# A change to a kernel

A Trainium2 kernel in Tile for eight cores. Each change is traced through the code before it is run; then its result is given, and at the end why.

## The inputs

From the reference program:

~~~python
kernel_name = 'mk_vit_tower_postln_d1_tok_img1024_r4_ba3360'
~~~

The reference program's inputs, by name, type and shape, before any split over the cores:

~~~text
x: bfloat16 [32, 3, 96, 96]
L0_tok_W: bfloat16 [256, 768]
L0_tok_b: bfloat16 [256]
L0_attn_bv_q: bfloat16 [16, 16]
L0_attn_bv_k: bfloat16 [16, 16]
L0_attn_bv_v: bfloat16 [16, 16]
L0_ffn_gate_w: bfloat16 [8, 256]
L0_ffn_gate_b: bfloat16 [8]
L0_ffn_w1: bfloat16 [8, 256, 352]
L0_ffn_b1: bfloat16 [8, 352]
L0_ffn_w3: bfloat16 [8, 256, 352]
L0_ffn_b3: bfloat16 [8, 352]
L0_ffn_w2: bfloat16 [8, 352, 256]
L0_ffn_b2: bfloat16 [8, 256]
L0_ffn_sw1: bfloat16 [256, 352]
L0_ffn_sb1: bfloat16 [352]
L0_ffn_sw3: bfloat16 [256, 352]
L0_ffn_sb3: bfloat16 [352]
L0_ffn_sw2: bfloat16 [352, 256]
L0_ffn_sb2: bfloat16 [256]
~~~

## The kernel

This version passes the check below.

~~~python
import numpy as np
import ml_dtypes
import concourse.bass as bass
import concourse.tile as tile
from concourse import mybir
from concourse.libnrt import (
    PhysicalAddress,
    get_dma_mask_from_physical,
    logical_to_physical_core_id,
)
F32 = mybir.dt.float32
BF = mybir.dt.bfloat16
ACT = mybir.ActivationFunctionType
OP = mybir.AluOpType
AX = mybir.AxisListType
NT = 144
NE, H, D = 8, 352, 256
NG = 9
EPS = 1e-5
def input_shard_spec():
    return {"x": (("core_a", "core_b", "hbm"), None, None, None)}
def _consts():
    c = np.zeros((128, 166), np.float32)
    c[:, :128] = np.eye(128)
    k = np.arange(128) % 64
    q = np.arange(36)
    c[:, 128:164] = (k[:, None] <= q[None, :]) & (k[:, None] < 36)
    par = (np.arange(128) // 16) % 2
    c[:, 164] = par == 0
    c[:, 165] = par == 1
    return c.astype(ml_dtypes.bfloat16)
def kernel(tc, ins, outs):
    nc = tc.nc
    ET = mybir.EngineType
    whole = lambda t: t[tuple(slice(None) for _ in t.shape)]
    ins = {k: whole(t) for k, t in ins.items()}
    out = whole(outs[0])
    with (
        tc.sbuf_pool(name="sb", bufs=1) as sb,
        tc.psum_pool(name="ps", bufs=1) as ps,
        tc.manual_schedule(engines={ET.PE, ET.Activation, ET.DVE, ET.Pool, ET.SP}),
    ):
        body(tc, nc, ins, out, sb, ps)
def body(tc, nc, ins, out, sb, ps):
    x = ins["x"]
    PE, V, S, G, SP = nc.tensor, nc.vector, nc.scalar, nc.gpsimd, nc.sync
    cst_d = nc.inline_tensor(_consts(), name="cst_table")
    cst = sb.tile([128, 166], BF, name="cst")
    wn = sb.tile([128, 2, 768], BF, name="wn")
    er = sb.tile([3, 256], BF, name="er")
    svr = sb.tile([128, 256], BF, name="svr")
    xs = sb.tile([72, 1536], BF, name="xs")
    SP.dma_start(out=xs[:], in_=x.rearrange("b c (h p) w -> (b c h) (p w)", p=16))
    S.dma_start(out=wn[:], in_=ins["L0_tok_W"].rearrange("(k p) d -> p k d", p=128))
    G.dma_start(out=cst[:], in_=cst_d[:, :])
    dum = sb.tile([128, 1], F32, name="dum")
    V.memset(dum[:], 0.0)
    S.activation(dum[:], dum[:], ACT.Silu)
    S.dma_start(out=er[0:1, :], in_=ins["L0_tok_b"].unsqueeze(0))
    S.dma_start(out=er[1:2, :], in_=ins["L0_attn_bv_q"].rearrange("h d -> (h d)").unsqueeze(0))
    S.dma_start(out=er[2:3, :], in_=ins["L0_attn_bv_k"].rearrange("h d -> (h d)").unsqueeze(0))
    S.dma_start(out=svr[:], in_=ins["L0_attn_bv_v"].rearrange("h d -> (h d)").partition_broadcast(128))
    sw1 = sb.tile([128, 2, H], BF, name="sw1")
    sw3 = sb.tile([128, 2, H], BF, name="sw3")
    sw2 = sb.tile([128, 3, D], BF, name="sw2")
    w1a = sb.tile([128, 2, NE, H], BF, name="w1a")
    w3a = sb.tile([128, 2, NE, H], BF, name="w3a")
    w2a = sb.tile([128, NE, 3, D], BF, name="w2a")
    SP.dma_start(out=sw1[:], in_=ins["L0_ffn_sw1"].rearrange("(k p) h -> p k h", p=128))
    SP.dma_start(out=sw3[:], in_=ins["L0_ffn_sw3"].rearrange("(k p) h -> p k h", p=128))
    for i in range(4):
        e0, e1 = 2 * i, 2 * i + 2
        for k in range(2):
            for t, nm in ((w1a, "L0_ffn_w1"), (w3a, "L0_ffn_w3")):
                SP.dma_start(out=t[:, k, e0:e1, :],
                             in_=ins[nm][e0:e1, k * 128:(k + 1) * 128, :].rearrange("e p h -> p e h"))
        if i == 0:
            SP.dma_start(out=sw2[:, 0:2, :], in_=ins["L0_ffn_sw2"][0:256, :].rearrange("(c p) d -> p c d", p=128))
            SP.dma_start(out=sw2[0:96, 2, :], in_=ins["L0_ffn_sw2"][256:352, :])
        for e in range(e0, e1):
            SP.dma_start(out=w2a[:, e, 0:2, :], in_=ins["L0_ffn_w2"][e, 0:256, :].rearrange("(c p) d -> p c d", p=128))
        SP.dma_start(out=w2a[0:96, e0:e1, 2, :], in_=ins["L0_ffn_w2"][e0:e1, 256:352, :].rearrange("e p d -> p e d"))
    gw = sb.tile([8, 256], BF, name="gw")
    br = sb.tile([9, 2, H], BF, name="br")
    gbr = sb.tile([128, 8], BF, name="gbr")
    b2r = sb.tile([9, 256], BF, name="b2r")
    wz = sb.tile([128, 512], BF, name="wz")
    V.memset(wz[:], 0.0)
    pT = sb.tile([128, 2, 3, 4, 64], BF, name="pT")
    V.memset(pT[:], 0.0)
    ones = sb.tile([1, 128], BF, name="ones")
    V.memset(ones[:], 1.0)
    kT = sb.tile([128, 2, 4, 64], F32, name="kT")
    V.memset(kT[:, :, :, 36:64], 0.0)
    ident = cst[:, 0:128]
    parm = cst[:, 164:166]
    identf = sb.tile([128, 128], F32, name="identf")
    V.tensor_copy(identf[:], ident)
    maskf = sb.tile([128, 36], F32, name="maskf")
    V.tensor_copy(maskf[:], cst[:, 128:164])
    G.dma_start(out=gw[:], in_=ins["L0_ffn_gate_w"][:, :])
    G.dma_start(out=br[0:8, 0, :], in_=ins["L0_ffn_b1"][:, :])
    G.dma_start(out=br[0:8, 1, :], in_=ins["L0_ffn_b3"][:, :])
    G.dma_start(out=br[8:9, 0, :], in_=ins["L0_ffn_sb1"].unsqueeze(0))
    G.dma_start(out=br[8:9, 1, :], in_=ins["L0_ffn_sb3"].unsqueeze(0))
    G.dma_start(out=gbr[:], in_=ins["L0_ffn_gate_b"].partition_broadcast(128))
    G.dma_start(out=b2r[0:8, :], in_=ins["L0_ffn_b2"][:, :])
    G.dma_start(out=b2r[8:9, :], in_=ins["L0_ffn_sb2"].unsqueeze(0))
    epst = sb.tile([128, 1], F32, name="epst")
    G.memset(epst[:], EPS)
    nhalf = sb.tile([128, 1], F32, name="nhalf")
    G.memset(nhalf[:], -0.5)
    every = [sb.tile([72, 8, 256], BF, name=f"every{p}") for p in range(2)]
    for p in range(2):
        G.memset(every[p][:], 0.0)
    xfT = sb.tile([128, 2, 2, 128], F32, name="xfT")
    rw = sb.tile([128, 2, 9], BF, name="rw")
    G.memset(rw[:], 1.0)
    zt = [sb.tile([128, 3, NT], BF, name=f"zt{i}") for i in range(NG)]
    for i in range(NG):
        G.memset(zt[i][96:128, 2, :], 0.0)
    def spin(n, tag):
        warm = ps.tile([128, 512], F32, name="warm", tag=tag, bufs=4 if tag == "A" else 1)
        for i in range(n):
            PE.matmul(warm[:], wz[:, 0:128], wz[:], start=True, stop=True)
    spin(9, "R1")
    xr = sb.tile([72, 2, 6, 128], BF, name="xr")
    for hf in range(2):
        V.tensor_copy(xr[:, hf].rearrange("r w (p q) -> r p w q", p=8),
                      xs[:].rearrange("r (f p w q) -> r f p w q", f=2, p=8, w=6)[:, hf])
    for hf in range(2):
        pps = ps.tile([128, 6, 4, 3, 6], BF, name="pps", tag="A", bufs=4)
        for w in range(6):
            PE.transpose(pps[:, w].rearrange("p b c h -> p (b c h)"), xr[:, hf, w, :], ident[0:72, 0:72])
        for c in range(3):
            cp = V.tensor_copy if hf == 0 else S.copy
            cp(pT[:, hf, c, :, 0:36].rearrange("p b (h w) -> p b h w", w=6),
               pps[:, :, :, c, :].rearrange("p w b h -> p b h w"))
    wT = sb.tile([128, 2, 3, 256], BF, name="wT")
    for hf, cs in ((0, (0, 1, 2)), (1, (0, 1)), (1, (2,))):
        n = len(cs)
        wps = ps.tile([128, n, 256], BF, name="wps", tag="A" if n > 1 else "B1", bufs=4 if n > 1 else 1)
        for c in cs:
            for e in range(2):
                PE.transpose(wps[:, c - cs[0], e * 128:(e + 1) * 128],
                             wn[:, e, c * 256 + hf * 128:c * 256 + hf * 128 + 128], ident)
        cp = S.copy if n == 2 else V.tensor_copy
        cp(wT[:, hf, cs[0]:cs[0] + n], wps[:])
    spin(1, "R0")
    cps = ps.tile([128, 2, 3], F32, name="cps", tag="B0")
    for c in range(2):
        PE.matmul(cps[:, c, :], er[:, c * 128:(c + 1) * 128], ident[0:3, 0:3], start=True, stop=True)
    spin(1, "R0")
    ec = sb.tile([128, 2, 3], F32, name="ec")
    V.tensor_copy(ec[:], cps[:])
    tokb = lambda c: ec[:, c, 0:1]
    sg = sb.tile([128, 2, 2], F32, name="sg")
    S.activation(sg[:], ec[:, :, 1:3], ACT.Sign)
    msk = sb.tile([128, 2, 2], F32, name="msk")
    for c in range(2):
        V.tensor_scalar(msk[:, c, :], parm, sg[:, c, 0:1], sg[:, c, 1:2], OP.mult, OP.mult)
    qT = sb.tile([128, 2, 2, NT], F32, name="qT")
    pieces = [(hf, c) for hf in range(2) for c in range(3)]
    hpss = [ps.tile([128, NT], F32, name="hps", tag=f"B{e}") for e in range(2)]
    for hf in range(2):
        for e in range(2):
            for c in range(3):
                PE.matmul(hpss[e][:].rearrange("p (b t) -> p b t", b=4), wT[:, hf, c, e * 128:(e + 1) * 128],
                          pT[:, hf, c, :, 0:36], start=(hf == 0 and c == 0), stop=(hf == 1 and c == 2))
    for e in (1, 0):
        h4 = hpss[e][:].rearrange("p (b t) -> p b t", b=4)
        if e == 0:
            S.activation(kT[:, e, :, 0:36], h4, ACT.Identity, bias=tokb(e))
        else:
            V.tensor_scalar(kT[:, e, :, 0:36], h4, tokb(e), None, OP.add)
    q4 = lambda e, par: qT[:, e, par, :].rearrange("p (b t) -> p b t", b=4)
    S.activation(q4(1, 0), kT[:, 1, :, 0:36], ACT.Copy, scale=msk[:, 1, 0:1])
    for e, par in ((0, 0), (0, 1), (1, 1)):
        V.tensor_scalar(q4(e, par), kT[:, e, :, 0:36], msk[:, e, par:par + 1], None, OP.mult)
    svh = sb.tile([128, 256], F32, name="svh")
    S.activation(svh[:], svr[:], ACT.Sign)
    R = []
    vt = sb.tile([128, 2, 256], F32, name="vt")
    def rows(p):
        r = ps.tile([128, 256], F32, name=f"R{p}", tag=f"R{p}")
        R.append(r)
        PE.matmul(r[:], ones[:], er[0:1, :], start=True, stop=False)
        for n, (hf, c) in enumerate(pieces):
            PE.matmul(r[:], pT[:, hf, c, 2 * p:2 * p + 2, :].rearrange("p b t -> p (b t)"), wT[:, hf, c, :],
                      start=False, stop=(n == 5))
        V.scalar_tensor_tensor(vt[:, p, :], r[:], 0.5, svh[:], OP.mult, OP.mult)
    rows(0)
    at = []
    for j in range(4):
        s_ = ps.tile([128, 2, 2, 2, 36], F32, name=f"S{j}", tag="A", bufs=4)
        for s in range(2):
            for p in range(2):
                for c in range(2):
                    i = 2 * p + s
                    PE.matmul(s_[64 * s:64 * s + 64, p, c, :, :], kT[32 * j:32 * j + 32, c, i, :],
                              qT[32 * j:32 * j + 32, c, :, 36 * i:36 * i + 36],
                              start=True, stop=True, tile_position=(32 * j, 64 * s), skip_group_check=True)
        a = sb.tile([128, 8, 36], F32, name=f"at{j}")
        S.activation(a[:], s_[:].rearrange("p a b c q -> p (a b c) q"), ACT.Tanh, scale=0.5)
        V.scalar_tensor_tensor(a[:], a[:], 1.0, maskf[:].unsqueeze(1).broadcast_to((128, 8, 36)), OP.add, OP.mult)
        at.append(a[:].rearrange("p (a b c) q -> p a b c q", a=2, b=2))
    rows(1)
    bps = ps.tile([128, 70], F32, name="bps", tag="B0")
    def tail_columns():
        for m in range(2):
            for c in range(3):
                n = 128 if c < 2 else 96
                PE.matmul(bps[0:n, (m * 3 + c) * 9:(m * 3 + c) * 9 + 9], br[:, m, c * 128:c * 128 + n], ident[0:9, 0:9], start=True, stop=True)
        for c in range(2):
            PE.matmul(bps[:, 54 + c * 8:62 + c * 8], gw[:, c * 128:(c + 1) * 128], ident[0:8, 0:8], start=True, stop=True)
    cb = sb.tile([128, 2, 3, 9], F32, name="cb")
    gwT = sb.tile([128, 2, 8], F32, name="gwT")
    G.memset(cb[:], 0.0)
    stat = sb.tile([128, 2, 6], F32, name="stat")
    mv = sb.tile([128, 2, 2], F32, name="mv")
    rs1 = sb.tile([128, 2], F32, name="rs1")
    xf = sb.tile([128, 2, 256], F32, name="xf")
    nmr = sb.tile([128, 1], F32, name="nmr")
    for p in range(2):
        for j in range(4):
            for c in range(2):
                for par in range(2):
                    hd = c * 8 + j * 2 + par
                    for s in range(2):
                        PE.matmul(R[p][64 * s:64 * s + 36, hd * 16:hd * 16 + 16],
                                  at[j][64 * s:64 * s + 64, p, c, par, :],
                                  vt[64 * s:64 * s + 64, p, hd * 16:hd * 16 + 16],
                                  start=False, stop=True, tile_position=(64 * s, 64 * s), skip_group_check=True)
        if p == 0:
            tail_columns()
        else:
            spin(5, "B1")
        V.bn_stats(stat[:, p, :], R[p][:])
        V.bn_aggr(mv[:, p, :], stat[:, p, :])
        V.tensor_scalar(mv[:, p, 1:2], mv[:, p, 1:2], EPS, None, OP.add)
        G.tensor_tensor(rs1[:, p:p + 1], mv[:, p, 1:2], nhalf[:], OP.pow)
        if p == 0:
            V.tensor_copy(gwT[:], bps[:, 54:70].rearrange("p (c e) -> p c e", c=2))
            V.tensor_scalar(nmr[:], mv[:, 0, 0:1], rs1[:, 0:1], -1.0, OP.mult, OP.mult)
            S.copy(cb[:, :, 0:2, :], bps[:, 0:54].rearrange("p (m c e) -> p m c e", m=2, c=3)[:, :, 0:2, :])
            S.copy(cb[0:96, :, 2, :], bps[0:96, 0:54].rearrange("p (m c e) -> p m c e", m=2, c=3)[:, :, 2, :])
            S.activation(xf[:, 0, :], R[0][:], ACT.Identity, bias=nmr[:], scale=rs1[:, 0:1])
    V.tensor_scalar(xf[:, 1, :], R[1][:], mv[:, 1, 0:1], rs1[:, 1:2], OP.subtract, OP.mult)
    xT = sb.tile([128, 2, NT], BF, name="xT")
    lg = ps.tile([128, 2, 8], F32, name="lg", tag="R0")
    def logits(p):
        for c in range(2):
            PE.matmul(lg[:, p, :], xfT[:, c, p, :], gwT[:, c, :], start=(c == 0), stop=(c == 1))
    tps = [ps.tile([128, 2, 128], F32, name="tp", tag=f"B{1 - p}") for p in range(2)]
    xTv = xT[:].rearrange("p c (a s t) -> p c a s t", a=2, t=36)
    for p in range(2):
        for c in range(2):
            PE.transpose(tps[p][:, c, :], xf[:, p, c * 128:(c + 1) * 128], identf[:])
        tv = tps[p][:].rearrange("p c (s t) -> p c s t", t=64)[:, :, :, 0:36]
        if p == 0:
            S.copy(xfT[:, :, 0, :], tps[0][:])
            S.copy(xTv[:, :, 0], xfT[:, :, 0, :].rearrange("p c (s t) -> p c s t", t=64)[:, :, :, 0:36])
        else:
            V.tensor_copy(xTv[:, :, 1], tv)
            S.copy(xfT[:, :, 1, :], tps[1][:])
    with tc.collective(replica_groups=[list(range(8))], shared_outs=[every[0][:], every[1][:]], sems=2) as cc:
        order = [8] + list(range(8))
        def mats(e):
            if e == 8:
                return sw1, sw3
            return w1a[:, :, e, :], w3a[:, :, e, :]
        h1 = [sb.tile([128, NT], F32, name=f"h1_{i}") for i in range(9)]
        sts = [sb.tile([128, 3, NT], BF, name=f"st{i}") for i in range(NG)]
        hts = [sb.tile([128, 3, NT], BF, name=f"ht{i}") for i in range(NG)]
        hp = {}
        def up_pe(g, which=(0, 1)):
            a1, a3 = mats(order[g])
            if g not in hp:
                tags = (("B1", 1), ("R0", 1)) if g % 3 == 2 else (("A", 4), ("A", 4))
                hp[g] = [ps.tile([128, 3, NT], F32, name=f"hp{m}", tag=t, bufs=n) for m, (t, n) in zip((1, 3), tags)]
            for z in which:
                t, a = hp[g][z], (a1, a3)[z]
                for c in range(3):
                    n = 128 if c < 2 else 96
                    for k in range(2):
                        PE.matmul(t[0:n, c, :], a[:, k, c * 128:c * 128 + n], xT[:, k, :], start=(k == 0), stop=(k == 1))
        def up_h1(g, chunks=(0, 1, 2)):
            for c in chunks:
                n = 128 if c < 2 else 96
                S.activation(h1[(3 * g + c) % 9][0:n, :], hp[g][0][0:n, c, :], ACT.Identity,
                             bias=cb[0:n, 0, c, order[g]:order[g] + 1])
        def up_z(g, chunks=(0, 1, 2)):
            for c in chunks:
                n = 128 if c < 2 else 96
                V.scalar_tensor_tensor(zt[g][0:n, c, :], hp[g][1][0:n, c, :], cb[0:n, 1, c, order[g]:order[g] + 1],
                                       h1[(3 * g + c) % 9][0:n, :], OP.add, OP.mult)
        def up_elem(g):
            up_h1(g)
            up_z(g)
        def up_silu(g, q=slice(0, 3)):
            S.activation(sts[g][:, q, :], zt[g][:, q, :], ACT.Silu)
        def gate(g, pieces=(slice(0, 3),), silu=True):
            for q in pieces:
                n = q.stop - q.start
                if silu:
                    up_silu(g, q)
                if g > 0:
                    (G if g in (2, 4, 6) else V).tensor_tensor(hts[g][:, q, :], sts[g][:, q, :],
                                    Rb[:, order[g], :].unsqueeze(1).broadcast_to((128, n, NT)), OP.mult)
        Y = ps.tile([128, 2, NT], F32, name="Y", tag="R1")
        def down(g):
            e = order[g]
            h = sts[g] if g == 0 else hts[g]
            for c in range(3):
                n = 128 if c < 2 else 96
                a2 = sw2[0:n, c, :] if e == 8 else w2a[0:n, e, c, :]
                for d in range(2):
                    PE.matmul(Y[:, d, :], a2[:, d * 128:(d + 1) * 128], h[0:n, c, :],
                              start=(g == 0 and c == 0 and d == 0), stop=False, skip_group_check=True)
        Rb = sb.tile([128, NE, NT], BF, name="Rb")
        logits(0)
        up_pe(0, (0,))
        up_h1(0)
        logits(1)
        up_pe(0, (1,))
        up_pe(1)
        up_pe(2)
        small = lambda name, shape=(128, 2, 8): sb.tile(list(shape), F32, name=name)
        wide = lambda t: t.unsqueeze(2).broadcast_to((128, 2, 8))
        mx, sm = small("mx", (128, 2)), small("sm", (128, 2))
        xm, th, den, ex, sc, bs, m8 = (small(n) for n in ("xm", "th", "den", "ex", "sc", "bs", "m8"))
        V.tensor_reduce(mx[:], lg[:], axis=AX.X, op=OP.max)
        V.tensor_tensor(xm[:], lg[:], wide(mx[:]), OP.subtract)
        S.activation(th[:], xm[:], ACT.Tanh, scale=0.5)
        up_h1(1)
        up_z(0, (0,))
        V.tensor_scalar(den[:], th[:], -1.0, 1.0, OP.mult, OP.add)
        up_z(0, (1,))
        V.reciprocal(den[:], den[:])
        V.scalar_tensor_tensor(ex[:], th[:], 1.0, den[:], OP.add, OP.mult)
        up_z(0, (2,))
        V.tensor_reduce(sm[:], ex[:], axis=AX.X, op=OP.add)
        up_pe(3)
        up_z(1, (0,))
        V.reciprocal(sm[:], sm[:])
        V.tensor_tensor(sc[:], ex[:], wide(sm[:]), OP.mult)
        V.tensor_tensor(bs[:], sc[:], gbr[:].unsqueeze(1).broadcast_to((128, 2, 8)), OP.add)
        up_z(1, (1,))
        for p in range(2):
            V.max(m8[:, p, :], bs[:, p, :])
        gate(0)
        up_h1(2)
        up_z(1, (2,))
        for p in range(2):
            V.scalar_tensor_tensor(rw[:, p, 0:8], bs[:, p, :], m8[:, p, 1:2], sc[:, p, :], OP.is_ge, OP.mult)
        up_silu(1)
        up_pe(4)
        down(0)
        def weights(b):
            n = min(3, 8 - 3 * b)
            rp = ps.tile([128, 3, NT], F32, name="rp", tag="B0")
            for i in range(n):
                for p in range(2):
                    PE.matmul(rp[:, i, 72 * p:72 * p + 72], rw[:, p, 3 * b + i:3 * b + i + 1].broadcast_to((128, 128)),
                              ident.rearrange("k (s t) -> k s t", t=64)[:, :, 0:36], start=True, stop=True)
            V.tensor_copy(Rb[:, 3 * b:3 * b + n, :], rp[:, 0:n, :])
        weights(0)
        up_z(2)
        up_pe(5)
        up_h1(3)
        up_silu(2)
        gate(1, silu=False)
        gate(2, silu=False)
        up_z(3)
        down(1)
        weights(1)
        rwp = ps.tile([9, 2, 128], BF, name="rwp", tag="B0")
        for p in range(2):
            PE.transpose(rwp[:, p, :], rw[:, p, :], ident)
        rwT = sb.tile([9, NT], BF, name="rwT")
        V.tensor_copy(rwT[:].rearrange("e (i t) -> e i t", t=36),
                      rwp[:].rearrange("e a (s t) -> e (a s) t", t=64)[:, :, 0:36])
        for g in range(2, NG):
            if g + 2 < NG:
                up_elem(g + 2)
            if g + 1 < NG - 1:
                gate(g + 1)
            elif g + 1 < NG:
                gate(g + 1, [slice(c, c + 1) for c in range(3)])
            if g + 4 < NG:
                up_pe(g + 4)
            if g == 2:
                weights(2)
            if g == 3:
                for d in range(2):
                    PE.matmul(Y[:, d, :], b2r[:, d * 128:(d + 1) * 128], rwT[:], start=False, stop=False, skip_group_check=True)
            down(g)
        S.activation(dum[:], epst[:], ACT.Sqrt)
        yT = sb.tile([128, 2, 2, 72], F32, name="yT")
        fin = [sb.tile([72, 256], BF, name=f"fin{p}") for p in range(2)]
        stat2 = sb.tile([72, 2, 6], F32, name="stat2")
        mv2 = sb.tile([72, 2, 2], F32, name="mv2")
        rs2 = sb.tile([72, 2], F32, name="rs2")
        F = []
        for p in range(2):
            V.tensor_tensor(yT[:, :, p, :].rearrange("p c (s t) -> p c s t", t=36),
                            Y[:].rearrange("p c (a s t) -> p c a s t", a=2, t=36)[:, :, p],
                            xfT[:, :, p, :].rearrange("p c (s t) -> p c s t", t=64)[:, :, :, 0:36], OP.add)
            f = ps.tile([72, 256], F32, name="F", tag=f"{'BR'[p]}0")
            F.append(f)
            for c in range(2):
                PE.transpose(f[:, c * 128:(c + 1) * 128], yT[:, c, p, :], identf[:])
        for p in range(2):
            V.bn_stats(stat2[:, p, :], F[p][:])
        for p in range(2):
            V.bn_aggr(mv2[:, p, :], stat2[:, p, :])
            S.activation(rs2[:, p:p + 1], mv2[:, p, 1:2], ACT.Sqrt, bias=epst[0:72, :])
        for p in range(2):
            V.reciprocal(rs2[:, p:p + 1], rs2[:, p:p + 1])
            V.tensor_scalar(fin[p][:], F[p][:], mv2[:, p, 0:1], rs2[:, p:p + 1], OP.subtract, OP.mult)
        for arm in tc.SwitchCoreId([mybir.EngineType.Pool], n=128):
            base = arm.logical - arm.logical % 8
            phys = [logical_to_physical_core_id(base + r, arm.node_id_4) for r in range(8)]
            masks = [get_dma_mask_from_physical(p, phys[0]) for p in phys]
            rank = arm.logical % 8
            if rank == 0:
                cc.wait_entry_barrier(synchronizes=[every[0][:], every[1][:]])
                for p in range(2):
                    cc.wait_inc(cc.sems[p], sum(bin(m).count("1") for m in masks[1:]), acquire=[every[p][:]])
                continue
            dst = PhysicalAddress.from_phys(phys[0])
            for p in range(2):
                cc.remote_dma(every[p][:, rank], fin[p][:], remote_sem=cc.sems[p], pid=dst.pnc, routing_id=dst.rid,
                              dma_engine_mask=masks[rank])
    ov = out.rearrange("(r a s) t d -> a (s t) r d", a=2, s=2)
    for p in range(2):
        S.dma_start(out=ov[p, :, 0], in_=fin[p][:])
        SP.dma_start(out=ov[p, :, 1:8], in_=every[p][:, 1:8])
~~~

## The check

Each version is built for the chip and then run in the instruction-level simulator with its race detector on. The run must end, and the outputs must be finite and agree with the reference within bounds. A version can fail by a data race, a semaphore race, a deadlock, NaN or inf, wrong values, a read of memory that it has not written, or a refusal by the build. The simulator fills memory that was never written with NaN and refuses most reads of bytes that still belong to an earlier tile. Tile gives a tile its slot at its first write; tiles of one tag take their slots in the order in which the code first writes them, while other ready work may be reordered; a deadlock over slots is found when the kernel is built. The race detector takes semaphore waits and drains, with what follows from them, as order. Queue order serves between TensorE's matmuls and transposes, except in the row-tile case below; on another engine it does not order a compute instruction's write after an earlier compute instruction's read, whatever the distance. It also counts as data races, when nothing orders them, two engines on one PSUM bank and 32-partition quadrant, reads included; two matmuls from different row tiles of one tiling mode into one bank and quadrant; and two Pool instructions in which different Q7 cores both read or both write the same 16 partitions, the cores being counted from each operand's start partition. A wait on an engine's compute instruction covers its earlier compute instructions. Most reads of SBUF or PSUM bytes last written under another tensor's name are refused, padding included.

## Change 1, to the kernel above

~~~diff
--- before.py
+++ after.py
@@ -2,6 +2,7 @@
 import ml_dtypes
 import concourse.bass as bass
 import concourse.tile as tile
+from concourse.masks import make_identity
 from concourse import mybir
 from concourse.libnrt import (
     PhysicalAddress,
@@ -20,14 +21,13 @@
 def input_shard_spec():
     return {"x": (("core_a", "core_b", "hbm"), None, None, None)}
 def _consts():
-    c = np.zeros((128, 166), np.float32)
-    c[:, :128] = np.eye(128)
+    c = np.zeros((128, 38), np.float32)
     k = np.arange(128) % 64
     q = np.arange(36)
-    c[:, 128:164] = (k[:, None] <= q[None, :]) & (k[:, None] < 36)
+    c[:, 0:36] = (k[:, None] <= q[None, :]) & (k[:, None] < 36)
     par = (np.arange(128) // 16) % 2
-    c[:, 164] = par == 0
-    c[:, 165] = par == 1
+    c[:, 36] = par == 0
+    c[:, 37] = par == 1
     return c.astype(ml_dtypes.bfloat16)
 def kernel(tc, ins, outs):
     nc = tc.nc
@@ -45,21 +45,28 @@
     x = ins["x"]
     PE, V, S, G, SP = nc.tensor, nc.vector, nc.scalar, nc.gpsimd, nc.sync
     cst_d = nc.inline_tensor(_consts(), name="cst_table")
-    cst = sb.tile([128, 166], BF, name="cst")
+    cst = sb.tile([128, 38], BF, name="cst")
     wn = sb.tile([128, 2, 768], BF, name="wn")
     er = sb.tile([3, 256], BF, name="er")
     svr = sb.tile([128, 256], BF, name="svr")
     xs = sb.tile([72, 1536], BF, name="xs")
     SP.dma_start(out=xs[:], in_=x.rearrange("b c (h p) w -> (b c h) (p w)", p=16))
-    S.dma_start(out=wn[:], in_=ins["L0_tok_W"].rearrange("(k p) d -> p k d", p=128))
-    G.dma_start(out=cst[:], in_=cst_d[:, :])
+    for c in range(3):
+        S.dma_start(out=wn[:, :, c * 256:(c + 1) * 256],
+                    in_=ins["L0_tok_W"][:, c * 256:(c + 1) * 256].rearrange("(k p) d -> p k d", p=128))
+    identb = sb.tile([128, 128], BF, name="identb")
+    ident = identb[:]
+    make_identity(nc, ident)
+    identf = sb.tile([128, 128], F32, name="identf")
+    G.tensor_copy(identf[:], ident)
+    SP.dma_start(out=er[0:1, :], in_=ins["L0_tok_b"].unsqueeze(0))
+    SP.dma_start(out=er[1:2, :], in_=ins["L0_attn_bv_q"].rearrange("h d -> (h d)").unsqueeze(0))
+    SP.dma_start(out=er[2:3, :], in_=ins["L0_attn_bv_k"].rearrange("h d -> (h d)").unsqueeze(0))
     dum = sb.tile([128, 1], F32, name="dum")
     V.memset(dum[:], 0.0)
-    S.activation(dum[:], dum[:], ACT.Silu)
-    S.dma_start(out=er[0:1, :], in_=ins["L0_tok_b"].unsqueeze(0))
-    S.dma_start(out=er[1:2, :], in_=ins["L0_attn_bv_q"].rearrange("h d -> (h d)").unsqueeze(0))
-    S.dma_start(out=er[2:3, :], in_=ins["L0_attn_bv_k"].rearrange("h d -> (h d)").unsqueeze(0))
-    S.dma_start(out=svr[:], in_=ins["L0_attn_bv_v"].rearrange("h d -> (h d)").partition_broadcast(128))
+    S.activation(dum[:], dum[:], ACT.Tanh)
+    G.dma_start(out=cst[:], in_=cst_d[:, :])
+    G.dma_start(out=svr[:], in_=ins["L0_attn_bv_v"].rearrange("h d -> (h d)").partition_broadcast(128))
     sw1 = sb.tile([128, 2, H], BF, name="sw1")
     sw3 = sb.tile([128, 2, H], BF, name="sw3")
     sw2 = sb.tile([128, 3, D], BF, name="sw2")
@@ -92,12 +99,8 @@
     V.memset(ones[:], 1.0)
     kT = sb.tile([128, 2, 4, 64], F32, name="kT")
     V.memset(kT[:, :, :, 36:64], 0.0)
-    ident = cst[:, 0:128]
-    parm = cst[:, 164:166]
-    identf = sb.tile([128, 128], F32, name="identf")
-    V.tensor_copy(identf[:], ident)
+    parm = cst[:, 36:38]
     maskf = sb.tile([128, 36], F32, name="maskf")
-    V.tensor_copy(maskf[:], cst[:, 128:164])
     G.dma_start(out=gw[:], in_=ins["L0_ffn_gate_w"][:, :])
     G.dma_start(out=br[0:8, 0, :], in_=ins["L0_ffn_b1"][:, :])
     G.dma_start(out=br[0:8, 1, :], in_=ins["L0_ffn_b3"][:, :])
@@ -110,8 +113,8 @@
     G.memset(epst[:], EPS)
     nhalf = sb.tile([128, 1], F32, name="nhalf")
     G.memset(nhalf[:], -0.5)
-    every = [sb.tile([72, 8, 256], BF, name=f"every{p}") for p in range(2)]
-    for p in range(2):
+    every = [sb.tile([72, 4, 256], BF, name=f"every{p}") for p in range(4)]
+    for p in range(4):
         G.memset(every[p][:], 0.0)
     xfT = sb.tile([128, 2, 2, 128], F32, name="xfT")
     rw = sb.tile([128, 2, 9], BF, name="rw")
@@ -123,7 +126,7 @@
         warm = ps.tile([128, 512], F32, name="warm", tag=tag, bufs=4 if tag == "A" else 1)
         for i in range(n):
             PE.matmul(warm[:], wz[:, 0:128], wz[:], start=True, stop=True)
-    spin(9, "R1")
+    spin(5, "R1")
     xr = sb.tile([72, 2, 6, 128], BF, name="xr")
     for hf in range(2):
         V.tensor_copy(xr[:, hf].rearrange("r w (p q) -> r p w q", p=8),
@@ -136,21 +139,22 @@
             cp = V.tensor_copy if hf == 0 else S.copy
             cp(pT[:, hf, c, :, 0:36].rearrange("p b (h w) -> p b h w", w=6),
                pps[:, :, :, c, :].rearrange("p w b h -> p b h w"))
-    wT = sb.tile([128, 2, 3, 256], BF, name="wT")
-    for hf, cs in ((0, (0, 1, 2)), (1, (0, 1)), (1, (2,))):
-        n = len(cs)
-        wps = ps.tile([128, n, 256], BF, name="wps", tag="A" if n > 1 else "B1", bufs=4 if n > 1 else 1)
-        for c in cs:
+    wT = sb.tile([128, 3, 2, 256], BF, name="wT")
+    for c in range(3):
+        wps = ps.tile([128, 2, 256], BF, name="wps", tag="B1" if c == 2 else "A", bufs=1 if c == 2 else 4)
+        for hf in range(2):
             for e in range(2):
-                PE.transpose(wps[:, c - cs[0], e * 128:(e + 1) * 128],
+                PE.transpose(wps[:, hf, e * 128:(e + 1) * 128],
                              wn[:, e, c * 256 + hf * 128:c * 256 + hf * 128 + 128], ident)
-        cp = S.copy if n == 2 else V.tensor_copy
-        cp(wT[:, hf, cs[0]:cs[0] + n], wps[:])
-    spin(1, "R0")
+        cp = S.copy if c == 1 else V.tensor_copy
+        cp(wT[:, c], wps[:])
+    V.tensor_copy(maskf[:], cst[:, 0:36])
     cps = ps.tile([128, 2, 3], F32, name="cps", tag="B0")
     for c in range(2):
         PE.matmul(cps[:, c, :], er[:, c * 128:(c + 1) * 128], ident[0:3, 0:3], start=True, stop=True)
-    spin(1, "R0")
+    R = [ps.tile([128, 256], F32, name=f"R{p}", tag=f"R{p}") for p in range(2)]
+    for p in range(2):
+        PE.matmul(R[p][:], ones[:], er[0:1, :], start=True, stop=False)
     ec = sb.tile([128, 2, 3], F32, name="ec")
     V.tensor_copy(ec[:], cps[:])
     tokb = lambda c: ec[:, c, 0:1]
@@ -160,13 +164,12 @@
     for c in range(2):
         V.tensor_scalar(msk[:, c, :], parm, sg[:, c, 0:1], sg[:, c, 1:2], OP.mult, OP.mult)
     qT = sb.tile([128, 2, 2, NT], F32, name="qT")
-    pieces = [(hf, c) for hf in range(2) for c in range(3)]
     hpss = [ps.tile([128, NT], F32, name="hps", tag=f"B{e}") for e in range(2)]
-    for hf in range(2):
+    for c in range(3):
         for e in range(2):
-            for c in range(3):
-                PE.matmul(hpss[e][:].rearrange("p (b t) -> p b t", b=4), wT[:, hf, c, e * 128:(e + 1) * 128],
-                          pT[:, hf, c, :, 0:36], start=(hf == 0 and c == 0), stop=(hf == 1 and c == 2))
+            for hf in range(2):
+                PE.matmul(hpss[e][:].rearrange("p (b t) -> p b t", b=4), wT[:, c, hf, e * 128:(e + 1) * 128],
+                          pT[:, hf, c, :, 0:36], start=(c == 0 and hf == 0), stop=(c == 2 and hf == 1))
     for e in (1, 0):
         h4 = hpss[e][:].rearrange("p (b t) -> p b t", b=4)
         if e == 0:
@@ -179,15 +182,13 @@
         V.tensor_scalar(q4(e, par), kT[:, e, :, 0:36], msk[:, e, par:par + 1], None, OP.mult)
     svh = sb.tile([128, 256], F32, name="svh")
     S.activation(svh[:], svr[:], ACT.Sign)
-    R = []
     vt = sb.tile([128, 2, 256], F32, name="vt")
     def rows(p):
-        r = ps.tile([128, 256], F32, name=f"R{p}", tag=f"R{p}")
-        R.append(r)
-        PE.matmul(r[:], ones[:], er[0:1, :], start=True, stop=False)
-        for n, (hf, c) in enumerate(pieces):
-            PE.matmul(r[:], pT[:, hf, c, 2 * p:2 * p + 2, :].rearrange("p b t -> p (b t)"), wT[:, hf, c, :],
-                      start=False, stop=(n == 5))
+        r = R[p]
+        for c in range(3):
+            for hf in range(2):
+                PE.matmul(r[:], pT[:, hf, c, 2 * p:2 * p + 2, :].rearrange("p b t -> p (b t)"), wT[:, c, hf, :],
+                          start=False, stop=(c == 2 and hf == 1))
         V.scalar_tensor_tensor(vt[:, p, :], r[:], 0.5, svh[:], OP.mult, OP.mult)
     rows(0)
     at = []
@@ -205,6 +206,7 @@
         V.scalar_tensor_tensor(a[:], a[:], 1.0, maskf[:].unsqueeze(1).broadcast_to((128, 8, 36)), OP.add, OP.mult)
         at.append(a[:].rearrange("p (a b c) q -> p a b c q", a=2, b=2))
     rows(1)
+    S.activation(dum[:], epst[:], ACT.Sqrt)
     bps = ps.tile([128, 70], F32, name="bps", tag="B0")
     def tail_columns():
         for m in range(2):
@@ -231,21 +233,20 @@
                                   at[j][64 * s:64 * s + 64, p, c, par, :],
                                   vt[64 * s:64 * s + 64, p, hd * 16:hd * 16 + 16],
                                   start=False, stop=True, tile_position=(64 * s, 64 * s), skip_group_check=True)
-        if p == 0:
+        if p == 1:
             tail_columns()
-        else:
             spin(5, "B1")
         V.bn_stats(stat[:, p, :], R[p][:])
         V.bn_aggr(mv[:, p, :], stat[:, p, :])
-        V.tensor_scalar(mv[:, p, 1:2], mv[:, p, 1:2], EPS, None, OP.add)
-        G.tensor_tensor(rs1[:, p:p + 1], mv[:, p, 1:2], nhalf[:], OP.pow)
+        S.activation(rs1[:, p:p + 1], mv[:, p, 1:2], ACT.Sqrt, bias=epst[:])
+        V.reciprocal(rs1[:, p:p + 1], rs1[:, p:p + 1])
         if p == 0:
-            V.tensor_copy(gwT[:], bps[:, 54:70].rearrange("p (c e) -> p c e", c=2))
             V.tensor_scalar(nmr[:], mv[:, 0, 0:1], rs1[:, 0:1], -1.0, OP.mult, OP.mult)
-            S.copy(cb[:, :, 0:2, :], bps[:, 0:54].rearrange("p (m c e) -> p m c e", m=2, c=3)[:, :, 0:2, :])
-            S.copy(cb[0:96, :, 2, :], bps[0:96, 0:54].rearrange("p (m c e) -> p m c e", m=2, c=3)[:, :, 2, :])
             S.activation(xf[:, 0, :], R[0][:], ACT.Identity, bias=nmr[:], scale=rs1[:, 0:1])
+    S.activation(dum[:], epst[:], ACT.Tanh)
     V.tensor_scalar(xf[:, 1, :], R[1][:], mv[:, 1, 0:1], rs1[:, 1:2], OP.subtract, OP.mult)
+    V.tensor_copy(gwT[:], bps[:, 54:70].rearrange("p (c e) -> p c e", c=2))
+    bv = bps[:, 0:54].rearrange("p (m c e) -> p m c e", m=2, c=3)
     xT = sb.tile([128, 2, NT], BF, name="xT")
     lg = ps.tile([128, 2, 8], F32, name="lg", tag="R0")
     def logits(p):
@@ -257,13 +258,11 @@
         for c in range(2):
             PE.transpose(tps[p][:, c, :], xf[:, p, c * 128:(c + 1) * 128], identf[:])
         tv = tps[p][:].rearrange("p c (s t) -> p c s t", t=64)[:, :, :, 0:36]
-        if p == 0:
-            S.copy(xfT[:, :, 0, :], tps[0][:])
-            S.copy(xTv[:, :, 0], xfT[:, :, 0, :].rearrange("p c (s t) -> p c s t", t=64)[:, :, :, 0:36])
-        else:
-            V.tensor_copy(xTv[:, :, 1], tv)
-            S.copy(xfT[:, :, 1, :], tps[1][:])
-    with tc.collective(replica_groups=[list(range(8))], shared_outs=[every[0][:], every[1][:]], sems=2) as cc:
+        V.tensor_copy(xTv[:, :, p], tv)
+        S.copy(xfT[:, :, p, :], tps[p][:])
+    S.copy(cb[:, :, 0:2, :], bv[:, :, 0:2, :])
+    S.copy(cb[0:96, :, 2, :], bv[0:96, :, 2, :])
+    with tc.collective(replica_groups=[list(range(8))], shared_outs=[t[:] for t in every], sems=4) as cc:
         order = [8] + list(range(8))
         def mats(e):
             if e == 8:
@@ -363,15 +362,15 @@
                 for p in range(2):
                     PE.matmul(rp[:, i, 72 * p:72 * p + 72], rw[:, p, 3 * b + i:3 * b + i + 1].broadcast_to((128, 128)),
                               ident.rearrange("k (s t) -> k s t", t=64)[:, :, 0:36], start=True, stop=True)
-            V.tensor_copy(Rb[:, 3 * b:3 * b + n, :], rp[:, 0:n, :])
+            (S.copy if b == 0 else V.tensor_copy)(Rb[:, 3 * b:3 * b + n, :], rp[:, 0:n, :])
+        up_z(2)
+        up_h1(3)
         weights(0)
-        up_z(2)
         up_pe(5)
-        up_h1(3)
         up_silu(2)
+        up_z(3)
         gate(1, silu=False)
         gate(2, silu=False)
-        up_z(3)
         down(1)
         weights(1)
         rwp = ps.tile([9, 2, 128], BF, name="rwp", tag="B0")
@@ -417,6 +416,7 @@
             S.activation(rs2[:, p:p + 1], mv2[:, p, 1:2], ACT.Sqrt, bias=epst[0:72, :])
         for p in range(2):
             V.reciprocal(rs2[:, p:p + 1], rs2[:, p:p + 1])
+        for p in range(2):
             V.tensor_scalar(fin[p][:], F[p][:], mv2[:, p, 0:1], rs2[:, p:p + 1], OP.subtract, OP.mult)
         for arm in tc.SwitchCoreId([mybir.EngineType.Pool], n=128):
             base = arm.logical - arm.logical % 8
@@ -424,15 +424,18 @@
             masks = [get_dma_mask_from_physical(p, phys[0]) for p in phys]
             rank = arm.logical % 8
             if rank == 0:
-                cc.wait_entry_barrier(synchronizes=[every[0][:], every[1][:]])
+                cc.wait_entry_barrier(synchronizes=[t[:] for t in every])
                 for p in range(2):
-                    cc.wait_inc(cc.sems[p], sum(bin(m).count("1") for m in masks[1:]), acquire=[every[p][:]])
+                    for d in range(2):
+                        cc.wait_inc(cc.sems[2 * p + d], sum(bin(m).count("1") for m in masks[max(1, 4 * d):4 * d + 4]),
+                                    acquire=[every[2 * p + d][:]])
                 continue
             dst = PhysicalAddress.from_phys(phys[0])
             for p in range(2):
-                cc.remote_dma(every[p][:, rank], fin[p][:], remote_sem=cc.sems[p], pid=dst.pnc, routing_id=dst.rid,
+                cc.remote_dma(every[2 * p + rank // 4][:, rank % 4], fin[p][:], remote_sem=cc.sems[2 * p + rank // 4], pid=dst.pnc, routing_id=dst.rid,
                               dma_engine_mask=masks[rank])
     ov = out.rearrange("(r a s) t d -> a (s t) r d", a=2, s=2)
     for p in range(2):
         S.dma_start(out=ov[p, :, 0], in_=fin[p][:])
-        SP.dma_start(out=ov[p, :, 1:8], in_=every[p][:, 1:8])
+        SP.dma_start(out=ov[p, :, 1:4], in_=every[2 * p][:, 1:4])
+        SP.dma_start(out=ov[p, :, 4:8], in_=every[2 * p + 1][:])
~~~

### Trace

1. Hunks in order.
 - Imports: adds `make_identity`.
 - `_consts`: 166 to 38 columns (mask 0:36, parity 36:38).
 - Head: `cst` shrinks; `wn` arrives in three DMAs; `identb` and `identf` are built on Pool; `er` loads move to SP, `cst` and `svr` to Pool; the dummy activation becomes Tanh.
 - Setup: `parm` is `cst[:, 36:38]`; the `maskf` copy moves down; `every` becomes four tiles [72, 4, 256].
 - `spin(9, "R1")` becomes `spin(5, "R1")`; the two R0 spins go.
 - `wT` becomes [128, 3, 2, 256]; `wps` uses tags A, A, B1.
 - `R` tiles are made and bias-seeded early; `hpss` and `rows` loops are reordered.
 - Norm: `tail_columns()` moves to p == 1; Pool `pow` becomes ACT Sqrt plus V reciprocal; `gwT` is read after the loop.
 - `tps` evacuation: both halves on V and S; the `cb` copies move behind it.
 - Collective: four shared outs, four semaphores; weight and gate order shifts; final split stores.

2. Constants. `maskf` reads `cst[:, 0:36]` and `parm` reads 36:38, matching the table. `ident` is written by `make_identity(nc, ident)` before any transpose; its body is not printed. `identf` is written by `G.tensor_copy(identf[:], ident)`, SBUF to SBUF, legal on Pool. Tile tracks both. `epst` is memset before its new readers in `S.activation(dum[:], epst[:], ACT.Sqrt)`.

3. Do `wn` and `wT` indices agree? `wn[:, e, c*256 + hf*128 ...]` for c = 2, hf = 1 is 640:768, inside the third DMA's 512:768. `wT[:, c, hf, e*128...]` is written by `cp(wT[:, c], wps[:])` with the [128, 2, 256] shape, and all readers use `wT[:, c, hf, ...]`. The same six products are summed.

4. PSUM before attention: A has four slots, taken by two `pps` and two `wps`; B1 by the third `wps`; B0 by `cps`. A `wps` is 1,024 bytes, inside a bank. The four `s_` tiles follow in A after the copies. `hpss` takes B0 after `V.tensor_copy(ec[:], cps[:])` and B1 after the third `wps` copy; both are written earlier in the code.

5. Can the early seeding of R lose its bias? R0 and R1 each own a bank. `start=True` seeds it, six `start=False` matmuls add, and no other tile uses those tags until `lg` and `Y`. The R1 warm tile has no reader and precedes it. The Trainium skill's PSUM page says a matmul without the first flag adds where the bit is set, so the bias survives.

6. Norm: `S.activation(rs1[:, p:p+1], mv[:, p, 1:2], ACT.Sqrt, bias=epst[:])`, then an in-place reciprocal gives 1/sqrt(var + eps). `nmr` and `xf` then read it. The arithmetic matches the old power.

7. Slots at the transposes. Tags B0 and B1 have one buffer each. `bps` has tag B0 and is now first written at p == 1. `spin(5, "B1")` takes B1. Then `tps = [... tag=f"B{1 - p}" ...]`: `tps[0]` is B1, `tps[1]` is B0. So the first transpose into `tps[1]` needs `bps` released, and a release depends on every accessor of `bps`.

8. Which accessors does `bps` have? `V.tensor_copy(gwT[:], bps[:, 54:70]...)` stands before the loop. The view `bv` only names bytes. Its readers are `S.copy(cb[:, :, 0:2, :], bv[:, :, 0:2, :])` and `S.copy(cb[0:96, :, 2, :], bv[0:96, :, 2, :])`, both placed after the loop.

9. Does ACT reach those copies? ACT order from the code: Tanh on `dum`, `S.copy(xfT[:, :, 0, :], tps[0][:])`, `S.copy(xfT[:, :, 1, :], tps[1][:])`, then the two `cb` copies. Trip p = 0 completes through B1. On trip p = 1, PE waits for B0; B0 waits for the `cb` copies; they sit behind `S.copy(xfT[:, :, 1, :], ...)`; that copy waits for PE's transpose. This is a cycle if ACT keeps written order.

10. Could the copies be pulled ahead? They depend on `bps` and the `cb` memset, so a free scheduler could issue them earlier. But the body runs under `tc.manual_schedule(engines={ET.PE, ET.Activation, ET.DVE, ET.Pool, ET.SP})`, which names ACT and PE. Its name indicates the written order per engine. The old code read `bps` on ACT before the transposes, so no such cycle existed. A similar-looking case, `up_pe(2)` taking R0 before the code's reads of `lg`, is different: those reads are on V, and V waits for nothing from `up_pe(2)`.

11. Shared banks: for p = 0, V and S both read `tps[0]`. Colliding reads on one bank and quadrant are an error, but Tile serializes same-bank accesses of two engines.

12. Collective: rank 5 writes `every[2p + 1][:, 1]` with `sems[2p + 1]`; rank 1 writes `every[2p][:, 1]`. Waits sum masks 1:4 for d = 0 and 4:8 for d = 1, matching the senders of each semaphore. Stores read slots 1:4 and all four of the second tile, covering ranks 1 to 7.

13. Later order: `up_h1(3)` writes `h1` 0 to 2, last read by `up_z(0)`, earlier in the code. `weights(0)` evacuates through S.copy before the gates. `up_pe(5)` needs B1 and R0 from `hp[2]`, whose `up_z(2)` is before it. No further cycle appears.

14. The only fault found is the B0 cycle among `bps`, `tps[1]` and the ACT order. With ACT in written order it is certain, and the build should report it. The remaining doubt is whether the scheduler may hoist the `cb` copies. The forecast is a deadlock.

Verdict before the run: it deadlocks (chance of passing: 24 in 100).

### Result

The version deadlocked.

~~~text
concourse.bass_interp.DeadlockException: Deadlock detected!
Tile tp_471 (needed by I-476, InstMatmult from kernel.py::259) is waiting for a slot of tag 'B0' of pool 'ps' (bufs=1); all of that tag's slots are held by bps_368.
If the tiles on a line above must be live at the same time, raise bufs= for their tag or give some of them another tag.
Core 0, ins I-477, InstMatmult from kernel.py::259 deadlocked waiting for instruction I-476, InstMatmult from kernel.py::259 to start in instruction I-477
Core 0, ins I-478, InstTensorCopy from kernel.py::261 deadlocked waiting for instruction I-477, InstMatmult from kernel.py::259 to complete in instruction I-478
Core 0, ins I-478, InstTensorCopy from kernel.py::261 deadlocked waiting for instruction I-476, InstMatmult from kernel.py::259 to complete in instruction I-478
Core 0, ins I-479, InstTensorCopy from kernel.py::262 deadlocked waiting for instruction I-477, InstMatmult from kernel.py::259 to complete in instruction I-479
Core 0, ins I-479, InstTensorCopy from kernel.py::262 deadlocked waiting for instruction I-476, InstMatmult from kernel.py::259 to complete in instruction I-479
Core 0, ins I-479, InstTensorCopy from kernel.py::262 deadlocked waiting for instruction I-478, InstTensorCopy from kernel.py::261 to complete in instruction I-479
Core 0, ins I-480, InstTensorCopy from kernel.py::263 deadlocked waiting for instruction I-479, InstTensorCopy from kernel.py::262 to start in instruction I-480
Core 0, ins I-481, InstTensorCopy from kernel.py::264 deadlocked waiting for instruction I-480, InstTensorCopy from kernel.py::263 to start in instruction I-481
Core 0, ins I-514, InstMatmult from kernel.py::254 deadlocked waiting for instruction I-477, InstMatmult from kernel.py::259 to start in instruction I-514
Core 0, ins I-515, InstMatmult from kernel.py::254 deadlocked waiting for instruction I-514, InstMatmult from 
~~~

## Trying a fix

Step 9 found this cycle. I-476, at line 259, is the first transpose into `tps[1]` (tp_471); bps_368 holds B0. I-480 and I-481, lines 263 and 264, are the `cb` copies, queued behind I-479, line 262. They must precede the second transpose trip.

~~~diff
--- before.py
+++ after.py
@@ -261,6 +261,7 @@
         V.tensor_copy(xTv[:, :, p], tv)
         S.copy(xfT[:, :, p, :], tps[p][:])
-    S.copy(cb[:, :, 0:2, :], bv[:, :, 0:2, :])
-    S.copy(cb[0:96, :, 2, :], bv[0:96, :, 2, :])
+        if p == 0:
+            S.copy(cb[:, :, 0:2, :], bv[:, :, 0:2, :])
+            S.copy(cb[0:96, :, 2, :], bv[0:96, :, 2, :])
     with tc.collective(replica_groups=[list(range(8))], shared_outs=[t[:] for t in every], sems=4) as cc:
         order = [8] + list(range(8))
~~~

The copies still follow the first evacuation, which needs only B1, and now precede the copy that reads `tps[1]`. They need only the finished `bps` matmuls and the `cb` memset, so B0 frees. No tile or byte is added. A later slot wait or a fault in the four-way collective could have been hidden, but the slots of A, B1 and R0 and the sender counts recount cleanly, so a pass is likely. Chance of passing: 87 in 100.

The patched version passed the check.

The pass confirms that the patched order removes the `B0` cycle; the patched version was not run on a chip. The patch cures the fault and gives up the `cb` copies' place behind `tps[1]`'s evacuation. "They must precede the second transpose trip" is wider than needed: standing ahead of Activation's copy that reads `tps[1]` would also serve, and tag `A` for `tps[1]` would also mend it by the slot count, both untested. "They need only" omits the `gwT` copy, which reads the same bank.

## Why change 1 failed

A tile takes a slot of its tag at its first write, and an earlier tile gives the slot up only after its last accessor. No accessor of the earlier tile may therefore wait, through a queue or through a dependency, for the later tile that needs its slot. The rule comes from the check's text for the first write, the Tile page for the release after all accessors, and the code's tags. In the passing kernel both `cb` copies were issued at `p == 0` of the norm loop, ahead of the transposes, so `B0` came free.

On a chip. The build stops while the instructions are being ordered, so no program exists and nothing reaches a chip.

The trace in hindsight. The deciding steps 7 to 9 hold: one `B0` slot, `bps` still to be read, and its readers queued on Activation behind a copy that needs the next `B0` tile.

One clause of step 1 is false: the `cst` load does not move to Pool, since `G.dma_start(out=cst[:], in_=cst_d[:, :])` stood on Pool before and is only issued later there. Nothing in the forecast rests on it.

Step 10 rested on the name `tc.manual_schedule` for Activation keeping written order; the message's wait of the first `cb` copy for the copy before it to start settles that doubt. The failing run tests nothing in steps 12 and 13. The patched version, which alters only where the two `cb` copies stand, contains the lines those steps discuss and met no fault there in the simulator, though no run tested those hunks alone. Step 6's arithmetic and step 12's count matching hold on recount against the code.

To carry over. When reads of a PSUM tile are moved later in a manually ordered kernel, check whether a later tile that needs the same slot, as the next tile of a one-slot tag does, is first written before them, and whether those reads must wait, through the reading engine's queue or a dependency, for that later tile.
